# A change to a kernel

A Trainium2 kernel in raw Bass. Each change is traced through the code before it is run; then its result is given, and at the end why.

## The inputs

The reference program's inputs, by name, type and shape:

~~~text
x: float32 [8, 100, 256]
ctx_512: float32 [8, 361, 128]
L0_attn_Wk: float32 [256, 256]
L0_attn_bk: float32 [256]
L0_attn_Wv: float32 [256, 1024]
L0_attn_bv: float32 [1024]
L0_attn_Wf: float32 [1024, 256]
L0_attn_bf: float32 [256]
L0_xattn_Wq: float32 [256, 256]
L0_xattn_bq: float32 [256]
L0_xattn_Wk: float32 [128, 256]
L0_xattn_bk: float32 [256]
L0_xattn_Wv: float32 [128, 256]
L0_xattn_bv: float32 [256]
L0_ffn_W_shared: float32 [256, 256]
L0_ffn_b_shared: float32 [256]
L0_ffn_W_experts: float32 [8, 256, 256]
L0_ffn_b_experts: float32 [8, 256]
L0_ffn_W_router: float32 [8, 256]
L0_ffn_b_router: float32 [8]
L1_attn_w_qkv: float32 [768, 256]
L1_attn_w_proj: float32 [256, 256]
L1_attn_b_proj: float32 [256]
L1_xattn_Wq: float32 [256, 256]
L1_xattn_bq: float32 [256]
L1_xattn_Wk: float32 [128, 256]
L1_xattn_bk: float32 [256]
L1_xattn_Wv: float32 [128, 256]
L1_xattn_bv: float32 [256]
L1_xattn_Wo: float32 [256, 256]
L1_xattn_bo: float32 [256]
L1_ffn_centroids: float32 [8, 256]
L1_ffn_routing_bias: float32 [8]
L1_ffn_Wfc_r: float32 [8, 1024, 256]
L1_ffn_Wproj_r: float32 [8, 256, 1024]
L1_ffn_Wfc_sh: float32 [2, 1024, 256]
L1_ffn_Wproj_sh: float32 [2, 256, 1024]
L2_attn_w_qkv: float32 [256, 768]
L2_attn_b_qkv: float32 [768]
L2_attn_w_proj: float32 [256, 256]
L2_attn_b_proj: float32 [256]
L2_xattn_Wq: float32 [256, 1024]
L2_xattn_Wk: float32 [128, 1024]
L2_xattn_Wv: float32 [128, 1024]
L2_xattn_Wo: float32 [1024, 256]
L2_xattn_bo: float32 [256]
L2_ffn_w1_w: float32 [1024, 256]
L2_ffn_w1_s: float32 [1024]
L2_ffn_w2_w: float32 [1024, 256]
L2_ffn_w2_s: float32 [1024]
L2_ffn_h1_w: float32 [1024, 1024]
L2_ffn_h1_s: float32 [1024]
L2_ffn_h2_w: float32 [1024, 1024]
L2_ffn_h2_s: float32 [1024]
L2_ffn_w3_w: float32 [256, 1024]
L2_ffn_w3_s: float32 [256]
L3_attn_Wq: float32 [256, 256]
L3_attn_Wk: float32 [256, 64]
L3_attn_Wv: float32 [256, 64]
L3_attn_Wo: float32 [256, 256]
L3_xattn_Wq: float32 [256, 256]
L3_xattn_Wkv: float32 [512, 128]
L3_xattn_Wo: float32 [256, 256]
L3_ffn_gru_w_ih: float32 [3072, 256]
L3_ffn_gru_w_hh: float32 [3072, 1024]
L3_ffn_expr_w: float32 [1024, 256]
L3_ffn_ctx_w: float32 [1024, 256]
L3_ffn_ctx_b: float32 [1024]
L3_ffn_gate_w: float32 [8, 512, 256]
L3_ffn_up_w: float32 [8, 512, 256]
L3_ffn_down_w: float32 [8, 256, 512]
L3_ffn_shared_gate_w: float32 [512, 256]
L3_ffn_shared_up_w: float32 [512, 256]
L3_ffn_shared_down_w: float32 [256, 512]
~~~

## The kernel

This version passes the check below. Parts that the changes do not touch are left out, as marked.

~~~python
from contextlib import ExitStack, contextmanager
import numpy as np
import concourse.bass as bass
from concourse import mybir
F32 = mybir.dt.float32
I32 = mybir.dt.int32
ACT = mybir.ActivationFunctionType
ALU = mybir.AluOpType
AX = mybir.AxisListType.X
B, S, D, E = 8, 100, 256, 8
T = B * S
P = 128
C = D // P
# ... lines 14 to 18 left out
F1, E1 = 1024, 10
F2 = 1024
F3, E3 = 512, 9
G, ED = 1024, 128
HALF = T // 2
# ... lines 24 to 34 left out
WA, WA_N = packing(
# ... lines 36 to 51 left out
AT_WORK = 21500
AT_PAIRS = 15300
AT_FW2 = 27900
AT_PJ3 = 31996
AT_FW = 34300
# ... lines 57 to 63 left out
MASKED_TILES = dict(causal=2, wide=0, first=2, whole=0, mixture=0, turned=0, cross=0, band=2)
SCALED = dict(causal=0, wide=8, first=0, whole=0, mixture=0, turned=1, cross=0, band=0)
PEAKS = dict(causal=0, wide=8, first=0, whole=1, mixture=0, turned=1, cross=0, band=0)
WA_USED = WA["r_a_bv"][0]
# ... lines 68 to 75 stand in the diff
        self.before, self.now = dict(d_evac=2, a_evac=2), {}
        self.lap, self.per, self.parity = None, {}, {"d": 0, "a": 0}
    def add(self, key, n=1):
        self.now[key] = self.now.get(key, 0) + n
        return self.now[key]
    def got(self, key):
        return self.now.get(key, 0)
    def value(self, key, n):
        value = self.before.get(key, 0) + n
        assert value > 0, (key, value)
        if self.lap is not None and self.per.get(key, 0):
            return self.lap * self.per[key] + value
        return value
    def wait(self, key, n):
        self.eng.wait_ge(self.sems[key], self.value(key, n))
    def next(self, key, n=1):
        self.wait(key, self.add(key, n))
    @contextmanager
    def laps(self, laps, per):
        for key, n in self.now.items():
            self.before[key] = self.before.get(key, 0) + n
        self.now, self.per = {}, per
        with self.eng.Fori(0, laps) as lap:
            self.lap = lap
            yield lap
        wrong = {key: n for key, n in self.now.items() if per.get(key) != n}
        assert not wrong, (wrong, self.now)
        for key, n in per.items():
            self.before[key] = self.before.get(key, 0) + laps * n
        self.now, self.lap, self.per = {}, None, {}
def build(nc, dram, out):
    with ExitStack() as ctx:
        def sb(name, shape):
            return ctx.enter_context(nc.sbuf_tensor(name, shape, F32))
        def scratch(name, shape):
            return nc.dram_tensor(name, shape, F32, kind="Internal").ap()
        X = sb("X", [S, B * D])
        XN = sb("XN", [S, B * D])
        XNT = sb("XNT", [P, C, T])
        const = sb("const_sb", [P, CONST_N])
        arena = sb("arena", [P, ARENA])
        stats = sb("stats", [S, B, 8])
        rstd = sb("rstd", [S, 2 * B])
        gates = sb("gates", [S, E1, B])
        gate_now = sb("gate_now", [S, B])
        idle = sb("idle", [S, 96])
        idle_g = sb("idle_g", [S, 1])
        small = sb("small", [S, 16, B, E])
        cent = sb("cent", [P, C * E])
        kone = sb("kone", [P, 1])
        causalT = sb("causalT", [S, S])
        peak = sb("peak", [S, 8])
# ... lines 128 to 133 left out
        pair_rows = scratch("pair_rows", (PAIR_TILES * P, D))
        pair_outs = scratch("pair_outs", (PAIR_TILES * P, D))
# ... lines 136 to 145 left out
        h0T = arena[:, AT_WORK:AT_WORK + 6400].rearrange("p (f t) -> p f t", f=8)
# ... lines 147 to 152 left out
        w3 = arena[:, 4096:6144].rearrange("p (f d) -> p f d", f=8)
        w3s = arena[:, 6144:6400]
# ... lines 155 to 162 stand in the diff
            a = arena[:, at_:at_ + n_]
            return a if len(dims) == 1 else a.rearrange("p (%s) -> p %s" % (" ".join(names_), " ".join(names_)), **dict(zip(names_[:-1], dims)))
# ... lines 165 to 170 stand in the diff
        pair_h = block_of(AT_PAIRS + 1280, 2, 8, P)
        pair_y = block_of(AT_PAIRS + 3328, 2, D)
# ... lines 173 to 182 left out
        rows_i = arena[0:S, at_sort + 444:at_sort + 460].bitcast(I32)
# ... lines 184 to 186 left out
        pair_back = arena[0:S, AT_W12:AT_W12 + 16 * D].rearrange("p (b k d) -> p b k d", b=B, k=2)
# ... lines 188 to 219 left out
        h3 = arena[:, 8192:8192 + 3200].rearrange("p (f t) -> p f t", f=4)
        silu3 = arena[:, 12288:12288 + 800].rearrange("p (r t) -> p r t", r=2)
# ... lines 222 to 296 left out
        names = (
            "d_full", "d_evac", "a_full", "a_evac",
            "xn", "root_in", "root_out", "gate_d", "gate_e", "turn0", "turn1", "v_step", "a_step", "silu", "phase", "raw",
            "gates0", "gates1", "pre", "rz_done", "n_in", "n_done", "h_new", "h_turned", "xw0", "xw1", "l_x0", "l_x1", "l_whh",
            "pen_in", "R_used", "zeroed",
# ... lines 302 to 308 stand in the diff
            "o_turn", "l_out")
        sem = {name: ctx.enter_context(nc.semaphore(name)) for name in names}
        block = ctx.enter_context(nc.Block())
# ... lines 312 to 317 stand in the diff
            n = own
            for p, kinds in KINDS.items():
                if p == ph:
                    return n + sum(table[kinds[m // B]] for m in range(i))
# ... lines 322 to 351 left out
        def _(pe):
            n = Count(pe, sem)
            def open_unit(ring):
                n.wait(ring + "_evac", n.got(ring + "_evac") - 1)
                bank = RING[ring] + n.parity[ring]
                n.parity[ring] ^= 1
                return banks[:, bank, :], n.add(ring + "_evac")
            def evacuated(ring, unit=None):
                n.wait(ring + "_evac", n.got(ring + "_evac") if unit is None else unit)
            def full(ring, last):
                last.then_inc(sem[ring + "_full"], 1)
                n.add(ring + "_full")
# ... lines 364 to 378 left out
            def wait(name, value):
                if passed.get(name, 0) < value:
                    pe.wait_ge(sem[name], value)
                    passed[name] = value
            opened, ring, held = [0, 0], [1], []
# ... lines 384 to 392 left out
            def need(*key):
                _, _, evac, value = unit_of(key)
# ... lines 395 to 688 left out
            def wide_step(ph, i, r, e):
# ... lines 690 to 722 left out
                if 0 <= p - 1 < 8 * B:
# ... lines 724 to 730 left out
                    for c, (lo, hi) in enumerate(EXACT):
                        for jj in range(2):
                            head = 2 * u + jj
                            last = nc.tensor.matmul(wide_out[0][64 * jj:64 * jj + 64, columns_of(u % 4)],
                                                    vW[0:hi - lo, j % 2, c, 64 * head:64 * head + 64],
                                                    pTw[0:hi - lo, (p - 1) % 2, jj, columns_of(c)], start=c == 0, stop=c == KC - 1,
                                                    skip_group_check=True)
# ... lines 738 to 741 left out
            def stream(ph):
# ... lines 743 to 794 left out
                wait("t_free", before(TILES_OF, ph, items_of(ph)))
                wait("sc_free", before(ROUNDS, ph, items_of(ph)))
                for e in range(2):
                    wait("m_evac%d" % e, opened[e])
# ... lines 799 to 810 left out
            def all_features(ring, parts, half):
                u, k = open_unit(ring)
                for i, (w, x) in enumerate(parts):
                    last = nc.tensor.matmul(u[:, 0:HALF], w, x[:, half * HALF:(half + 1) * HALF],
                                            start=i == 0, stop=i == len(parts) - 1)
                full(ring, last)
                return k
            def down(hid, w, chunks):
                for b in range(B):
                    tokens("d", [(hid[:, f, b * S:(b + 1) * S], w[:, f, :]) for f in range(chunks)], D)
# ... lines 821 to 830 left out
            def features(w, units):
# ... lines 832 to 839 stand in the diff
                    later = u[0:S, (b + 1) * E:B * E].rearrange("p (b e) -> p b e", e=E)
                    nc.tensor.matmul(later, ones[0:S, 0:S], chosen[:, b, :].unsqueeze(1).to_broadcast([S, B - 1 - b, E]),
                                     start=False, stop=b == B - 2, skip_group_check=True)
                for b in range(B):
# ... lines 844 to 859 stand in the diff
                        f = 4 * half + q
                        for kk in range(C):
# ... lines 862 to 902 stand in the diff
            pe.wait_ge(sem["l_w2"], 48)
# ... lines 904 to 925 left out
            def input_gates(i):
                rows = min(P, T - i * P)
                for q in range(6):
                    ring = "ad"[q % 2]
# ... lines 930 to 951 left out
            def gates(i, c, blocks, opens=False):
# ... lines 953 to 959 left out
            with pe.Fori(0, S // 2) as t:
                for i in range(2):
# ... lines 962 to 965 left out
                    gates(i, 0, (4, 5, 6, 7)).then_inc(sem["gates0"], 1)
                    gates(i, 1, (2, 3))
                    gates(i, 1, (4, 5, 6, 7)).then_inc(sem["gates1"], 1)
            pe.wait_ge(sem["l_ew"], 16)
            pe.wait_ge(sem["h_turned"], 2 * S + 2)
            for b in range(B):
                for j in range(2):
                    tokens("a", [(XNT[:, kk, b * S:(b + 1) * S], ew[:, kk, 512 * j:512 * j + 512]) for kk in range(C)], 512)
# ... lines 974 to 989 stand in the diff
            def take():
                n.next("a_full")
                bank = RING["a"] + n.parity["a"]
                n.parity["a"] ^= 1
                n.add("a_evac")
                return banks[:, bank, :]
            def evac(dst, rows, cols, func=ACT.Copy, scale=1.0):
                nc.scalar.activation(dst, like(dst, take()[0:rows, 0:cols]), func, scale=scale).then_inc(sem["a_evac"], 1)
            def taken(*key):
                u, full_, evac_, value = unit_of(key)
                act.wait_ge(sem[full_], value)
# ... lines 1001 to 1174 left out
            def features(units):
                for i in units:
                    evac(h0T[:, i // 2, i % 2 * HALF:i % 2 * HALF + HALF], P, HALF, ACT.Gelu)
# ... lines 1178 to 1191 left out
            gated = n.got("d_evac")
            for f in range(8):
                for half in range(2):
                    if 2 * f + half >= 2:
                        n.wait("d_evac", gated + 2 * f + half - 1)
                    u = take()
                    nc.scalar.activation(silu2[:, half, :], u[:, 0:HALF], ACT.Silu, scale=s2[:, 0, f:f + 1]
                                         ).then_inc(sem["a_evac"], 1)
            for i in range(16):
                dst = h1T if i < 8 else h0T
                for half in range(2):
                    u = take()
                    nc.scalar.activation(dst[:, i % 8, half * HALF:(half + 1) * HALF], u[:, 0:HALF], ACT.Gelu,
                                         scale=s2[:, 2 + i // 8, i % 8:i % 8 + 1]).then_inc(sem["a_evac"], 1)
# ... lines 1206 to 1226 left out
            for b in range(B):
                if b:
                    act.wait_ge(sem["R_used"], b)
                for j in range(2):
                    evac(ex[:, 512 * j:512 * j + 512], S, 512)
# ... lines 1232 to 1246 stand in the diff
            steps = [0]
            def step(ins):
                steps[0] += 1
                ins.then_inc(sem["v_step"], 1)
                dve.wait_ge(sem["v_step"], steps[0])
# ... lines 1252 to 1258 left out
            def laps(count, per):
                dve.sem_clear(sem["v_step"])
                steps[0] = 0
                with n.laps(count, per) as lap:
                    yield lap
                    settle()
                    dve.sem_clear(sem["v_step"])
                    steps[0] = 0
            def take():
                n.next("d_full")
                bank = RING["d"] + n.parity["d"]
                n.parity["d"] ^= 1
                n.add("d_evac")
                return banks[:, bank, :]
            def emptied(last):
                last.then_inc(sem["d_evac"], 1)
            def own():
                n.wait("d_evac", n.got("d_evac"))
            def kernel_rows(u, chunks, width=S):
                return u[:, 0:chunks * width].rearrange("p (k s) -> p k s", k=chunks)
            def evac(dst, rows, cols):
                emptied(nc.vector.tensor_copy(dst, like(dst, take()[0:rows, 0:cols])))
# ... lines 1281 to 1292 left out
            def pick_two(nb, value, score):
# ... lines 1294 to 1308 left out
            def shares(nb):
                t = lambda i: small[:, i, 0:nb, :]
                col = lambda i: small[:, i, 0:nb, 0:1]
                nc.vector.tensor_tensor(col(11), col(10), col(7), ALU.subtract).then_inc(sem["gate_d"], 1)
                n.add("gate_d")
                n.next("gate_e")
                step(nc.vector.tensor_scalar(col(2), col(12), 1.0, None, ALU.add))
                step(nc.vector.reciprocal(col(5), col(2)))
                step(nc.vector.tensor_tensor(col(7), col(12), col(5), ALU.mult))
            def top_two(nb, value, score, gate, ready):
                t = lambda i: small[:, i, 0:nb, :]
                col = lambda i: small[:, i, 0:nb, 0:1]
                wide_ = lambda a: a.to_broadcast([S, nb, E])
                pick_two(nb, value, score)
                shares(nb)
                step(nc.vector.tensor_tensor(t(3), t(8), wide_(col(5)), ALU.mult))
                step(nc.vector.tensor_tensor(t(4), t(9), wide_(col(7)), ALU.mult))
                ready(nc.vector.tensor_tensor(gate, t(3), t(4), ALU.add))
            def taken(*key):
                u, full_, evac_, value = unit_of(key)
                dve.wait_ge(sem[full_], value)
                return u, evac_
            def emptied_now(last, *key):
                _, _, evac_, value = unit_of(key)
# ... lines 1333 to 1414 left out
            def divided(ph, i):
                kind, oT = kind_of(ph, i), mem[ph]["oT"]
                if kind == "whole":
                    u, _ = taken(ph, "pv", i)
                    xs = X[:, (i % B) * D:(i % B + 1) * D]
# ... lines 1420 to 1426 left out
            def add_out(ph, i):
                u, _ = taken(ph, "out", i)
                xs = X[:, (i % B) * D:(i % B + 1) * D]
# ... lines 1430 to 1442 left out
            def expert_pair(ph, i, j):
                b = i % B
                xs = X[:, b * D:(b + 1) * D]
# ... lines 1446 to 1463 left out
            def wide_step(ph, i, r, e):
# ... lines 1465 to 1485 left out
                if 0 <= p + 8 < 8 * B and v_ < 6:
                    c, half = v_ // 2, v_ % 2
                    u_, evac_ = taken(ph, "vW", j, v_)
# ... lines 1489 to 1541 left out
            nc.vector.memset(stats[:, :, :], 0.0).then_inc(sem["d_evac"], 2)
            nc.vector.memset(small[:, :, :, :], 0.0).then_inc(sem["a_evac"], 2)
# ... lines 1544 to 1553 left out
            def norm_all():
# ... lines 1555 to 1564 left out
                last.then_inc(sem["xn"], 1)
                n.next("xn")
# ... lines 1567 to 1578 stand in the diff
                nc.vector.tensor_tensor(below, rank.unsqueeze(1).to_broadcast([S, E, E]), rank.unsqueeze(2).to_broadcast([S, E, E]), ALU.is_gt)
                nc.vector.tensor_scalar(steps_of, rank, float(P), -float(P), ALU.mult, ALU.add)
                for k in range(3):
                    last = nc.vector.tensor_scalar(tile_no[:, k * E:k * E + E], rank[0:1], -1.0, float(E * (k + 1)), ALU.mult, ALU.add)
                step(last)
            def pairs_chosen():
                nc.vector.tensor_tensor(chosen, small[:, 8], small[:, 9], ALU.add).then_inc(sem["picked"], 1)
            def pairs_placed():
# ... lines 1587 to 1601 left out
                nc.vector.tensor_copy(rows_i, rows_f.rearrange("p k b -> p (k b)")).then_inc(sem["placed"], 1)
# ... lines 1603 to 1607 left out
                nc.vector.tensor_copy(tiles_i, tiles_f).then_inc(sem["tiles_known"], 1)
            def shared_rows(then=None):
                for b in range(B):
                    xs = X[:, b * D:(b + 1) * D]
                    emptied(nc.vector.tensor_tensor(xs, xs, take()[0:S, 0:D], ALU.add))
                    if then is not None:
# ... lines 1614 to 1637 stand in the diff
                            last = nc.vector.scalar_tensor_tensor(xs, pair_back[:, b, k, :], small[:, 5 + 2 * k, b, 0:1], xs, ALU.mult, ALU.add)
                        step(last)
            phase_over()
# ... lines 1641 to 1648 left out
            n.wait("d_evac", n.got("d_evac"))
            signal("raw")
            dve.wait_ge(sem["raw"], 2)
            pick_two(B, small[:, 0], small[:, 1])
            pairs_chosen()
# ... lines 1654 to 1661 stand in the diff
            dve.wait_ge(sem["l_wb"], 16 * 4)
            stream("B")
            phase_over()
# ... lines 1665 to 1673 left out
            for b in range(B):
                xs = X[:, b * D:(b + 1) * D]
# ... lines 1676 to 1684 left out
            n.wait("a_evac", n.got("a_evac"))
# ... lines 1686 to 1707 left out
            with dve.Fori(0, S // 2) as t:
                for i in range(2):
                    for c in range(2):
# ... lines 1711 to 1713 left out
                        dve.wait_ge(sem["gates%d" % c], 2 * t + i + 1)
# ... lines 1715 to 1730 left out
                settle()
                dve.sem_clear(sem["v_step"])
                steps[0] = 0
            eight = lambda a: a.rearrange("p (e d) -> p e d", d=ED)
            dve.wait_ge(sem["h_turned"], 2 * S + 2)
            for b in range(B):
                dve.wait_ge(sem["l_R%d" % (b % 2)], 16 * (b // 2 + 1))
                rb = R[:, b % 2, :]
                step(nc.vector.tensor_tensor(prod, rb, rb, ALU.mult))
                step(nc.vector.tensor_reduce(dots[:, 0, b, :], eight(prod), AX, ALU.add))
# ... lines 1741 to 1745 left out
                n.wait("a_evac", n.add("a_evac", 2))
# ... lines 1747 to 1781 left out
            emptied(nc.vector.tensor_scalar(pen[:, 9:10], take()[0:S, 0:1], 1.0 / T, 1.0, ALU.mult, ALU.add))
# ... lines 1783 to 1801 stand in the diff
            def step(ins):
                steps[0] += 1
                ins.then_inc(sem["g_step"], 1)
                pool.wait_ge(sem["g_step"], steps[0])
# ... lines 1806 to 1818 left out
            def presets(ph):
                step(nc.gpsimd.memset(mem[ph]["vX"], 0.0))
                step(nc.gpsimd.memset(mem[ph]["tops"], 0.0))
                for u in range(2):
# ... lines 1823 to 1828 stand in the diff
            presets("A")
# ... lines 1830 to 1832 left out
            for g in range(2):
                norm_group("A", 0, g)
                pool.wait_ge(sem["ln"], g + 1)
                for b in range(4 * g, 4 * g + 4):
                    xs = X[:, b * D:(b + 1) * D]
# ... lines 1838 to 1846 left out
            pool.wait_ge(sem["phase"], 1)
# ... lines 1848 to 1858 stand in the diff
            pool.wait_ge(sem["l_wb"], 16 * 4)
# ... lines 1860 to 1872 stand in the diff
            for g in range(2):
                norm_group("C", 0, g)
            pool.wait_ge(sem["set_open"], 1)
            presets("C")
            step(nc.gpsimd.memset(vS.rearrange("p b (j e) -> p (b j) e", j=4)[:, :, HD:], 1.0))
# ... lines 1878 to 1883 stand in the diff
                sp.dma_start(dst, dram[name]).then_inc(sem[s], n)
            load(const[:, :], "const", "l_const")
            sp.dma_start(X[:, :].rearrange("s (b d) -> s b d", b=B), dram["x"].rearrange("b s d -> s b d")).then_inc(sem["l_x"], 16)
            n = Count(sp, sem)
            first_end = WA["x_wq"][0]
            sp.dma_start(arena[:, 0:first_end], dram["WA"][:, 0:first_end]).then_inc(sem["l_wa0"], 16)
            def row_of(name):
                at_, n_ = WA[name]
                return dram["WA"][0:1, at_:at_ + n_]
            f_at, f_n = WA["f_b"]
            for b in range(4):
                sp.dma_start(f_b4[32 * b:32 * b + 9, :], dram["WA"][0:9, f_at:f_at + f_n]).then_inc(sem["l_small"], 16)
# ... lines 1896 to 1904 left out
            sp.dma_start(arena[:, first_end:WA_USED], dram["WA"][:, first_end:WA_USED]).then_inc(sem["l_wa"], 16)
# ... lines 1906 to 1908 left out
            sp.dma_start(cent[:, :], dram["centroids"]).then_inc(sem["l_rb"], 16)
            sp.dma_start(rbias[:, :], dram["routing_bias"].partition_broadcast(S)).then_inc(sem["l_rb"], 16)
            turned_rows = turned.rearrange("b (c p s) -> b p c s", c=C, p=P)
            turned_back = turned.rearrange("b (s d) -> b s d", s=S)
            for b in range(B):
                _, _, evac_, value = unit_of(("A", "pv", 3 * B + b))
                sp.wait_ge(sem[evac_], value)
                sp.dma_start(turned_rows[b], XNT[:, :, columns_of(b)]).then_inc(sem["o_turn"], 16)
                sp.wait_ge(sem["o_turn"], 16 * b + 16)
                if b >= 2:
                    _, full_, _, value = unit_of(("A", "oR", 3 * B + b - 2))
                    sp.wait_ge(sem[full_], value)
                sp.dma_start(XN[:, b * D:(b + 1) * D], turned_back[b]).then_inc(sem["turn%d" % (b % 2)], 16)
            fcs = dram["fc"].rearrange("(e p) n -> e p n", e=E1)
            pjs = dram["pj"].rearrange("(e p) n -> e p n", e=E1)
            words = lambda at_, n_: arena[:, at_:at_ + n_]
            sp.wait_ge(sem["phase"], 1)
            sp.dma_start(words(up_at[1], 2048), fcs[E]).then_inc(sem["l_shared"], 16)
            sp.wait_ge(sem["l_shared"], 16)
            sp.dma_start(words(down_at[1], 2048), pjs[E]).then_inc(sem["l_shared"], 16)
            sp.wait_ge(sem["zero_set"], 1)
            sp.dma_start(pair_rows.rearrange("(t p) d -> p t d", p=P), pair_y[:, 0].unsqueeze(1).to_broadcast([P, PAIR_TILES, D])
                         ).then_inc(sem["l_zero"], 16)
            sp.dma_start(arena[:, 0:WB_USED], dram["WB"][:, 0:WB_USED]).then_inc(sem["l_wb"], 16)
# ... lines 1933 to 1936 left out
            sp.dma_start(mem["B"]["ctx"], ctx_rows).then_inc(sem["l_ctxs"], 16)
            sp.wait_ge(sem["l_wb"], 48)
# ... lines 1939 to 1982 stand in the diff
            sp.wait_ge(sem["phase"], 3)
            load(arena[:, 6400:6432], "s2", "l_w2")
            load(arena[:, 4096:6144], "w3", "l_w3")
            sp.dma_start(w3s[0:S, :], dram["w3s"].partition_broadcast(S)).then_inc(sem["l_w3"], 16)
            def load_last_pair():
                load(arena[:, AT_WC:AT_WC + WC_N], "WC", "l_wc")
                sp.dma_start(mem["C"]["ctx"], ctx_rows).then_inc(sem["l_ctxs"], 16)
# ... lines 1990 to 2001 left out
            for i in range(16):
                if i >= 4:
                    sp.wait_ge(sem["a_evac"], MARK["slots"][i - 4])
# ... lines 2005 to 2007 left out
            sp.wait_ge(sem["phase"], 4)
# ... lines 2009 to 2018 left out
            for i in range(TILES):
                rows = min(P, T - i * P)
                sp.wait_ge(sem["a_evac"], MARK["xw"]["a_evac"] + 3 * i + 3)
                sp.wait_ge(sem["d_evac"], MARK["xw"]["d_evac"] + 3 * i + 3 + (i > 0))
# ... lines 2023 to 2047 left out
            sp.wait_ge(sem["l_h1"], 64 * (S // 2 + 1))
            for b in range(B):
# ... lines 2050 to 2066 stand in the diff
def pad_heads(w):
    w = w.reshape(-1, H, HD)
# ... lines 2069 to 2098 left out
def layouts(a):
# ... lines 2100 to 2142 left out
    return dict(
        const=pack(CONST, CONST_N, constants()), x=a["x"], ctxT=context.reshape(B * CTX, NKP),
        WA=pack(WA, WA_N, wa), WB=pack(WB, WB_N, wb), WC=pack(WC, WC_N, wc),
# ... lines 2146 to 2153 left out
        dn=stack(list(t("down_w")) + [t("shared_down_w")]))
def kernel(**inputs):
# ... lines 2156 to 2159 left out
    dram = {name: nc.dram_tensor(name, m.shape, F32, kind="ExternalInput").ap() for name, m in arrays.items()}
# ... lines 2161 to 2163 left out
~~~

## The check

Each version is built for the chip and then run in the instruction-level simulator with its race detector on. The run must end, and the outputs must be finite and agree with the reference within bounds. A version can fail by a data race, a semaphore race, a deadlock, NaN or inf, wrong values, a read of memory that it has not written, or a refusal by the build. The simulator fills memory that was never written with NaN and refuses most reads of bytes that still belong to an earlier tile.

## Change 1, to the kernel above

~~~diff
--- before.py
+++ after.py
@@ -68,8 +68,6 @@
 WB_USED = WB["r_bv"][0]
 SMALL_LOADS = 10
 PAIR_TILES = (T * 2 + E * (P - 1)) // P
-LAP_F3 = dict(d_evac=16, a_evac=8)
-LAP_F3.update(d_full=LAP_F3["d_evac"], a_full=LAP_F3["a_evac"])
 class Count:
     def __init__(self, eng, sems):
         self.eng, self.sems = eng, sems
@@ -155,8 +153,6 @@
         s2 = arena[:, 6400:6432].rearrange("p (m f) -> p m f", m=4)
         y2 = arena[:, 6656:6656 + 2 * D].rearrange("p (i d) -> p i d", i=2)
         silu2 = arena[:, AT_WORK2:AT_WORK2 + 800].rearrange("p (r t) -> p r t", r=2)
-        gu3 = arena[:, AT_FW:AT_FW + 2048].rearrange("p (u k f) -> p u k f", u=2, k=2)
-        dn3 = arena[:, AT_FW + 2048:AT_FW + 3072].rearrange("p (f d) -> p f d", f=4)
         def block_of(at_, *dims):
             n_ = int(np.prod(dims))
             names_ = "abc"[:len(dims)]
@@ -165,6 +161,10 @@
         up_at = (AT_W12, AT_FW, AT_FW2)
         down_at = (AT_W12 + 2048, AT_FW + 2048, AT_PJ3)
         up_w = [block_of(a_, 2, 1024) for a_ in up_at]
+        gate_up_w = [block_of(a_, 2, 2, 512) for a_ in up_at]
+        held_down = block_of(AT_PJ3 + 1024, 4, D)
+        shared_slot = PAIR_TILES % 3
+        small_down_w = [block_of(a_, 4, D) for a_ in down_at]
         down_w = [block_of(a_, 8, D) for a_ in down_at]
         pair_x = block_of(AT_PAIRS, 3, D)
         pair_xT = block_of(AT_PAIRS + 768, 2, C, P)
@@ -302,7 +302,7 @@
             "m_full0", "m_full1", "m_evac0", "m_evac1", "sc_full", "sc_free", "t_full", "t_masked", "t_free", "t_free_d", "ln", "known", "rotated", "set_open", "set_done", "y_set", "psum_set", "g_step", "peaks", "scaled", "divided", "gelu", "gates_ready", "doubled",
             "l_ctxs", "l_wo", "l_wa0", "l_small",
             "picked", "placed", "tiles_known", "zero_set", "xt_full", "xt_evac", "y_ready",
-            "l_zero", "l_sorted", "l_up0", "l_up1", "l_up2", "l_down0", "l_down1", "l_down2", "l_shared",
+            "l_zero", "l_sorted", "l_held", "l_up0", "l_up1", "l_up2", "l_down0", "l_down1", "l_down2", "l_shared",
             "l_px0", "l_px1", "l_px2", "l_py0", "l_py1", "l_back0", "l_back1", "l_back2", "l_back3",
             "l_const", "l_x", "l_wa", "l_wb", "l_wc", "l_rb", "l_w2", "l_s0", "l_s1",
             "l_s2", "l_s3", "l_w3", "l_gru", "l_cw", "l_h0", "l_h1", "l_gu", "l_dn", "l_ew", "l_R0", "l_R1",
@@ -312,6 +312,10 @@
         RING = {"d": 4, "a": 6}
         MARK = {}
         UNIT = {}
+        def load_of(stage, t):
+            return 16 * (stage * sum(k % 3 == t % 3 for k in range(PAIR_TILES + 1)) + t // 3 + 1)
+        def rows_of(stage, t, ring):
+            return 16 * (stage * sum(k % ring == t % ring for k in range(PAIR_TILES)) + t // ring + 1)
         def kind_of(ph, i):
             return KINDS[ph][i // B] if 0 <= i < B * len(KINDS[ph]) else None
         def before(table, ph, i, own=0):
@@ -832,8 +836,8 @@
                 for i in units:
                     k = all_features("a", [(w[:, kk, i // 2 * P:i // 2 * P + P], XNT[:, kk, :]) for kk in range(C)], i % 2)
                 return n.value("a_full", k)
-            def sort_pairs(k):
-                pe.wait_ge(sem["picked"], k)
+            def sort_pairs(stage):
+                pe.wait_ge(sem["picked"], stage + 1)
                 u, _ = open_unit("d")
                 nc.tensor.matmul(u[0:S, 0:B * E], earlier, chosen.rearrange("p b e -> p (b e)"), start=True, stop=False, skip_group_check=True)
                 for b in range(B - 1):
@@ -844,16 +848,18 @@
                     last = nc.tensor.matmul(u[0:S, B * E:B * E + E], ones[0:S, 0:S], chosen[:, b, :], start=b == 0, stop=b == B - 1,
                                             skip_group_check=True)
                 full("d", last)
-            def turn_pairs(t):
-                pe.wait_ge(sem["l_px%d" % (t % 3)], 16 * (t // 3 + 1))
+            def turn_pairs(stage, t):
+                pe.wait_ge(sem["l_px%d" % (t % 3)], rows_of(stage, t, 3))
                 if t >= 2:
-                    pe.wait_ge(sem["xt_evac"], t - 1)
+                    pe.wait_ge(sem["xt_evac"], stage * PAIR_TILES + t - 1)
                 for kk in range(C):
                     last = nc.tensor.transpose(banks[:, t % 2, kk * P:kk * P + P], pair_x[:, t % 3, kk * P:kk * P + P], ident)
                 last.then_inc(sem["xt_full"], 1)
+            def pairs_ready(stage, t):
+                pe.wait_ge(sem["xt_evac"], stage * PAIR_TILES + t + 1)
+                pe.wait_ge(sem["l_up%d" % (t % 3)], load_of(stage, t) + (16 if stage and t % 3 == shared_slot else 0))
             def pairs_up(t):
-                pe.wait_ge(sem["xt_evac"], t + 1)
-                pe.wait_ge(sem["l_up%d" % (t % 3)], 16 * (t // 3 + 1))
+                pairs_ready(0, t)
                 for half in range(2):
                     u, k = open_unit("a")
                     for q in range(4):
@@ -862,41 +868,42 @@
                             last = nc.tensor.matmul(u[:, q * P:q * P + P], up_w[t % 3][:, kk, f * P:f * P + P], pair_xT[:, t % 2, kk, :],
                                                     start=kk == 0, stop=kk == C - 1, skip_group_check=True)
                     full("a", last)
-                MARK["up"].append(n.value("a_full", k))
+                MARK["up0"].append(n.value("a_full", k))
                 return k
             def pairs_down(t, k):
                 evacuated("a", k)
-                pe.wait_ge(sem["l_down%d" % (t % 3)], 16 * (t // 3 + 1))
+                pe.wait_ge(sem["l_down%d" % (t % 3)], load_of(0, t))
                 u, k = open_unit("d")
                 for f in range(8):
                     last = nc.tensor.matmul(u[:, 0:D], pair_h[:, t % 2, f, :], down_w[t % 3][:, f, :], start=f == 0, stop=f == 7)
                 full("d", last)
-                MARK["down"].append(n.value("d_full", k))
-            MARK["up"], MARK["down"] = [], []
+                MARK["down0"].append(n.value("d_full", k))
+            for name in ("up0", "down0", "up1", "down1"):
+                MARK[name] = []
             pe.wait_ge(sem["l_shared"], 16)
             features(up_w[1], range(8))
-            sort_pairs(1)
+            sort_pairs(0)
             MARK["shared1_up"] = features(up_w[1], range(8, 16))
             evacuated("a")
             pe.wait_ge(sem["l_shared"], 32)
             down(h0T, down_w[1], 8)
             MARK["shared1_down"] = n.value("d_full", n.got("d_evac"))
-            turn_pairs(0)
+            turn_pairs(0, 0)
             ups = []
             RING["a"] = 2
             for t in range(PAIR_TILES + 1):
                 if t + 1 < PAIR_TILES:
-                    turn_pairs(t + 1)
+                    turn_pairs(0, t + 1)
                 if t < PAIR_TILES:
                     ups.append(pairs_up(t))
                 if t >= 1:
                     pairs_down(t - 1, ups[t - 1])
             RING["a"] = 6
-            pe.wait_ge(sem["l_up%d" % (PAIR_TILES % 3)], 16 * (PAIR_TILES // 3 + 1))
-            features(up_w[PAIR_TILES % 3], range(16))
+            pe.wait_ge(sem["l_up%d" % shared_slot], load_of(0, PAIR_TILES))
+            features(up_w[shared_slot], range(16))
             evacuated("a")
-            pe.wait_ge(sem["l_down%d" % (PAIR_TILES % 3)], 16 * (PAIR_TILES // 3 + 1))
-            down(h0T, down_w[PAIR_TILES % 3], 8)
+            pe.wait_ge(sem["l_down%d" % shared_slot], load_of(0, PAIR_TILES))
+            down(h0T, down_w[shared_slot], 8)
             pe.wait_ge(sem["l_wb"], 16 * 4)
             stream("B")
             turn_all()
@@ -974,16 +981,46 @@
             pe.wait_ge(sem["pen_in"], 1)
             u, k = open_unit("d")
             full("d", nc.tensor.matmul(u[0:S, 0:1], ones[0:S, 0:S], pen[:, 8:9], start=True, stop=True))
-            MARK["F3"] = {key: n.value(key, n.got(key)) for key in ("d_evac", "a_evac")}
-            with n.laps(E3, LAP_F3) as e:
-                pe.wait_ge(sem["l_gu"], 16 * e + 16)
+            def gated_up(t):
+                pairs_ready(1, t)
+                for u_, ring in enumerate("ad"):
+                    u, k = open_unit(ring)
+                    for f in range(4):
+                        for kk in range(C):
+                            last = nc.tensor.matmul(u[:, f * P:f * P + P], gate_up_w[t % 3][:, u_, kk, f * P:f * P + P], pair_xT[:, t % 2, kk, :],
+                                                    start=kk == 0, stop=kk == C - 1, skip_group_check=True)
+                    full(ring, last)
+                MARK["up1"].append(n.value("d_full", k))
+                return k
+            def gated_down(t, k):
+                evacuated("d", k)
+                pe.wait_ge(sem["l_down%d" % (t % 3)], load_of(1, t))
+                u, k = open_unit("d")
                 for f in range(4):
-                    for half in range(2):
-                        all_features("a", [(gu3[:, 0, kk, f * P:(f + 1) * P], XNT[:, kk, :]) for kk in range(C)], half)
-                        all_features("d", [(gu3[:, 1, kk, f * P:(f + 1) * P], XNT[:, kk, :]) for kk in range(C)], half)
-                evacuated("d")
-                pe.wait_ge(sem["l_dn"], 16 * e + 16)
-                down(h3, dn3, 4)
+                    last = nc.tensor.matmul(u[:, 0:D], pair_h[:, t % 2, f, :], small_down_w[t % 3][:, f, :], start=f == 0, stop=f == 3)
+                full("d", last)
+                MARK["down1"].append(n.value("d_full", k))
+            def gated_features(f):
+                for half in range(2):
+                    for u_, ring in enumerate("ad"):
+                        all_features(ring, [(gate_up_w[shared_slot][:, u_, kk, f * P:(f + 1) * P], XNT[:, kk, :]) for kk in range(C)], half)
+            pe.wait_ge(sem["l_up%d" % shared_slot], load_of(1, shared_slot))
+            gated_features(0)
+            sort_pairs(1)
+            for f in range(1, 4):
+                gated_features(f)
+            MARK["shared3_up"] = n.value("d_full", n.got("d_full"))
+            turn_pairs(1, 0)
+            ups = []
+            for t in range(PAIR_TILES + 1):
+                if t + 1 < PAIR_TILES:
+                    turn_pairs(1, t + 1)
+                if t < PAIR_TILES:
+                    ups.append(gated_up(t))
+                if t >= 1:
+                    gated_down(t - 1, ups[t - 1])
+            pe.wait_ge(sem["l_held"], 16)
+            down(h3, held_down, 4)
         @block.scalar
         def _(act):
             n = Count(act, sem)
@@ -1232,15 +1269,22 @@
             for i, norms in enumerate((dots[:, 0:2], small[:, 7])):
                 act.wait_ge(sem["root_in"], i + 1)
                 nc.scalar.activation(norms, norms, ACT.Sqrt).then_inc(sem["root_out"], 1)
+            n.add("d_evac")
+            gated = n.got("d_evac")
+            def gated_features(i):
+                u = take()
+                if i >= 2:
+                    n.wait("d_evac", gated + i - 1 + (1 if i >= 4 else 0))
+                nc.scalar.activation(silu3[:, i % 2, :], u[:, 0:HALF], ACT.Silu).then_inc(sem["a_evac"], 1)
+            for i in range(2):
+                gated_features(i)
             n.wait("gate_d", n.add("gate_d"))
             nc.scalar.activation(small[:, 12, :, 0], small[:, 11, :, 0], ACT.Exp).then_inc(sem["gate_e"], 1)
             n.add("gate_e")
-            n.add("d_evac")
-            with n.laps(E3, LAP_F3):
-                for i in range(8):
-                    n.wait("d_evac", i - 1)
-                    u = take()
-                    nc.scalar.activation(silu3[:, i % 2, :], u[:, 0:HALF], ACT.Silu).then_inc(sem["a_evac"], 1)
+            for i in range(2, 8):
+                gated_features(i)
+            for t in range(PAIR_TILES):
+                evac(pair_h[:, t % 2, 4:8, :].rearrange("p f t -> p (f t)"), P, 512, ACT.Silu)
         @block.vector
         def _(dve):
             n = Count(dve, sem)
@@ -1567,12 +1611,6 @@
                 n.add("a_evac", B)
             def phase_over():
                 signal("phase")
-            def experts(lap_gate):
-                step(nc.vector.tensor_copy(gate_now[:, :].unsqueeze(1), gates[:, bass.ds(lap_gate, 1), :]))
-            def weighted():
-                for b in range(B):
-                    xs = X[:, b * D:(b + 1) * D]
-                    emptied(nc.vector.scalar_tensor_tensor(xs, take()[0:S, 0:D], gate_now[:, b:b + 1], xs, ALU.mult, ALU.add))
             def sort_tables():
                 rank = cst("rank")[0:S, :]
                 nc.vector.tensor_scalar(earlier, cst("causal")[0:S, :], -1.0, None, ALU.is_lt)
@@ -1614,24 +1652,28 @@
                         own()
                         then(b)
                 own()
-            def pair_tiles():
+            def pair_tiles(stage):
                 def turned(t):
-                    dve.wait_ge(sem["xt_full"], t + 1)
+                    dve.wait_ge(sem["xt_full"], stage * PAIR_TILES + t + 1)
                     nc.vector.tensor_copy(pair_xT[:, t % 2].rearrange("p k t -> p (k t)"), banks[:, t % 2, 0:D]).then_inc(sem["xt_evac"], 1)
                 turned(0)
                 for t in range(PAIR_TILES + 1):
                     if t + 1 < PAIR_TILES:
                         turned(t + 1)
+                    if stage == 1 and t < PAIR_TILES:
+                        n.next("a_evac")
+                        emptied(nc.vector.tensor_tensor(pair_h[:, t % 2, 0:4, :].rearrange("p f t -> p (f t)"), take()[:, 0:512],
+                                                        pair_h[:, t % 2, 4:8, :].rearrange("p f t -> p (f t)"), ALU.mult))
                     if t >= 1:
                         k = t - 1
                         u = take()
                         if k >= 2:
-                            dve.wait_ge(sem["l_py%d" % (k % 2)], 16 * (k // 2))
+                            dve.wait_ge(sem["l_py%d" % (k % 2)], rows_of(stage, k - 2, 2))
                         emptied(nc.vector.tensor_copy(pair_y[:, k % 2], u[:, 0:D]))
                         signal("y_ready")
-            def pairs_back():
+            def pairs_back(stage):
                 for g in range(4):
-                    dve.wait_ge(sem["l_back%d" % g], 64)
+                    dve.wait_ge(sem["l_back%d" % g], 64 * stage + 64)
                     for k in range(2):
                         for b in range(2 * g, 2 * g + 2):
                             xs = X[:, b * D:(b + 1) * D]
@@ -1654,8 +1696,8 @@
             pairs_placed()
             shares(B)
             shared_rows()
-            pair_tiles()
-            pairs_back()
+            pair_tiles(0)
+            pairs_back(0)
             shared_rows(statistics)
             n.add("a_evac", 32 + 2 * PAIR_TILES)
             phase_over()
@@ -1783,19 +1825,21 @@
             own()
             step(nc.vector.tensor_scalar(t(0), t(6), pen[:, 9:10], None, ALU.mult))
             step(nc.vector.tensor_copy(t(1), t(0)))
-            top_two(B, small[:, 0], small[:, 1], gates[:, 0:E, :].rearrange("p e b -> p b e"), step)
-            step(nc.vector.memset(gates[:, E:E1, :], 1.0))
-            phase_over()
-            with laps(E3, LAP_F3) as e:
-                experts(e)
-                for f in range(4):
-                    for half in range(2):
-                        n.next("a_evac")
-                        emptied(nc.vector.tensor_tensor(h3[:, f, half * HALF:(half + 1) * HALF], take()[:, 0:HALF],
-                                                        silu3[:, half, :], ALU.mult))
-                weighted()
-                own()
-            phase_over()
+            pick_two(B, small[:, 0], small[:, 1])
+            pairs_chosen()
+            def gated_features(i):
+                n.next("a_evac")
+                emptied(nc.vector.tensor_tensor(h3[:, i // 2, i % 2 * HALF:i % 2 * HALF + HALF], take()[:, 0:HALF], silu3[:, i % 2, :], ALU.mult))
+            for i in range(2):
+                gated_features(i)
+            sort_tables()
+            pairs_placed()
+            shares(B)
+            for i in range(2, 8):
+                gated_features(i)
+            pair_tiles(1)
+            pairs_back(1)
+            shared_rows(lambda b: phase_over() if b % 4 == 3 else None)
         @block.gpsimd
         def _(pool):
             steps = [0]
@@ -1823,6 +1867,20 @@
                     head_ones = mem[ph]["vX"][:, u].rearrange("p c (h e) -> p c h e", h=H)
                     nc.gpsimd.memset(head_ones[0:120, 0:2, :, HD:], 1.0)
                     step(nc.gpsimd.memset(head_ones[0:KR, 2:3, :, HD:], 1.0))
+            def scatter(stage):
+                pool.wait_ge(sem["placed"], stage + 1)
+                for b in range(B):
+                    for k in range(2):
+                        nc.gpsimd.indirect_dma_start(pair_rows[:, :], bass.IndirectOffsetOnAxis(ap=rows_i[:, k * B + b:k * B + b + 1], axis=0),
+                                                     XN[:, b * D:(b + 1) * D], None).then_inc(sem["l_sorted"], 16)
+            def gather(stage):
+                for i in range(2):
+                    pool.wait_ge(sem["l_py%d" % i], rows_of(stage, PAIR_TILES - 2 + i, 2))
+                for b in range(B):
+                    for k in range(2):
+                        nc.gpsimd.indirect_dma_start(pair_back[:, b, k, :], None, pair_outs[:, :],
+                                                     bass.IndirectOffsetOnAxis(ap=rows_i[:, k * B + b:k * B + b + 1], axis=0)
+                                                     ).then_inc(sem["l_back%d" % (b // 2)], 16)
             pool.wait_ge(sem["l_const"], 16)
             for lo, hi in ((ident[:, 16:17], ident[:, 48:49]), (kone[:, :], ident[:, 80:81]), (kone[:, :], ident[:, 112:113])):
                 step(nc.gpsimd.tensor_tensor(kone[:, :], lo, hi, ALU.add))
@@ -1848,11 +1906,7 @@
             step(nc.gpsimd.memset(pair_y[:, 0], 0.0))
             nc.gpsimd.memset(idle_g[:, :], 0.0).then_inc(sem["zero_set"], 1)
             pool.wait_ge(sem["l_zero"], 16)
-            pool.wait_ge(sem["placed"], 1)
-            for b in range(B):
-                for k in range(2):
-                    nc.gpsimd.indirect_dma_start(pair_rows[:, :], bass.IndirectOffsetOnAxis(ap=rows_i[:, k * B + b:k * B + b + 1], axis=0),
-                                                 XN[:, b * D:(b + 1) * D], None).then_inc(sem["l_sorted"], 16)
+            scatter(0)
             head_ones = mem["B"]["vC"].rearrange("p u (h e) -> p (u h) e", e=32)[:, :, HD:]
             step(nc.gpsimd.memset(head_ones, 1.0))
             step(nc.gpsimd.memset(mem["B"]["tops"], 0.0))
@@ -1860,13 +1914,7 @@
             step(nc.gpsimd.tensor_scalar(cbq, wb("bq"), 0.25, None, ALU.mult))
             step(nc.gpsimd.tensor_scalar(cbk, wb("bk"), kone[:, :], None, ALU.add))
             nc.gpsimd.memset(idle_g[:, :], 0.0).then_inc(sem["set_done"], 1)
-            for i in range(2):
-                pool.wait_ge(sem["l_py%d" % i], 16 * ((PAIR_TILES + 1 - i) // 2))
-            for b in range(B):
-                for k in range(2):
-                    nc.gpsimd.indirect_dma_start(pair_back[:, b, k, :], None, pair_outs[:, :],
-                                                 bass.IndirectOffsetOnAxis(ap=rows_i[:, k * B + b:k * B + b + 1], axis=0)
-                                                 ).then_inc(sem["l_back%d" % (b // 2)], 16)
+            gather(0)
             for s in range(2):
                 for g in range(2):
                     norm_group("B", s, g)
@@ -1878,6 +1926,8 @@
             nc.gpsimd.memset(idle_g[:, :], 0.0).then_inc(sem["set_done"], 1)
             for g in range(2):
                 norm_group("C", 1, g)
+            scatter(1)
+            gather(1)
         @block.sync
         def _(sp):
             def load(dst, name, s, n=16):
@@ -1939,44 +1989,51 @@
             sp.dma_start(arena[16:17, WB["wo"][0]:WB["wo"][0] + D], bias_of("r_bo")).then_inc(sem["l_wb"], 16)
             def expert_of(t):
                 return sp.value_load(tiles_i[0:1, t:t + 1], min_val=0, max_val=E - 1)
-            def load_up(t):
-                if t == 1:
+            def load_up(stage, t):
+                if t == 1 and stage == 0:
                     sp.wait_ge(sem["a_full"], MARK["shared1_up"])
+                if t == shared_slot and stage == 1:
+                    sp.wait_ge(sem["d_full"], MARK["shared3_up"])
                 if t >= 3:
-                    sp.wait_ge(sem["a_full"], MARK["up"][t - 3])
-                sp.dma_start(words(up_at[t % 3], 2048), fcs[bass.ds(expert_of(t), 1)].rearrange("o p n -> (o p) n")
-                             if t < PAIR_TILES else fcs[E + 1]).then_inc(sem["l_up%d" % (t % 3)], 16)
-            def load_down(t):
-                if t == 1:
+                    sp.wait_ge(sem["da"[stage == 0] + "_full"], MARK["up%d" % stage][t - 3])
+                experts = (fcs, gus)[stage]
+                sp.dma_start(words(up_at[t % 3], 2048), experts[bass.ds(expert_of(t), 1)].rearrange("o p n -> (o p) n")
+                             if t < PAIR_TILES else experts[E + 1]).then_inc(sem["l_up%d" % (t % 3)], 16)
+            def load_down(stage, t):
+                if t == 1 and stage == 0:
                     sp.wait_ge(sem["d_full"], MARK["shared1_down"])
                 if t >= 3:
-                    sp.wait_ge(sem["d_full"], MARK["down"][t - 3])
-                sp.dma_start(words(down_at[t % 3], 2048), pjs[bass.ds(expert_of(t), 1)].rearrange("o p n -> (o p) n")
-                             if t < PAIR_TILES else pjs[E + 1]).then_inc(sem["l_down%d" % (t % 3)], 16)
-            def load_rows(t):
+                    sp.wait_ge(sem["d_full"], MARK["down%d" % stage][t - 3])
+                experts, n_ = ((pjs, 2048), (dns, 1024))[stage]
+                sp.dma_start(words(down_at[t % 3], n_), experts[bass.ds(expert_of(t), 1)].rearrange("o p n -> (o p) n")
+                             if t < PAIR_TILES else experts[E + 1]).then_inc(sem["l_down%d" % (t % 3)], 16)
+            def load_rows(stage, t):
                 if t >= 3:
-                    sp.wait_ge(sem["xt_full"], t - 2)
+                    sp.wait_ge(sem["xt_full"], stage * PAIR_TILES + t - 2)
                 sp.dma_start(pair_x[:, t % 3], pair_rows[t * P:t * P + P]).then_inc(sem["l_px%d" % (t % 3)], 16)
-            def store_rows(t):
-                sp.wait_ge(sem["y_ready"], t + 1)
+            def store_rows(stage, t):
+                sp.wait_ge(sem["y_ready"], stage * PAIR_TILES + t + 1)
                 sp.dma_start(pair_outs[t * P:t * P + P], pair_y[:, t % 2]).then_inc(sem["l_py%d" % (t % 2)], 16)
-            sp.wait_ge(sem["tiles_known"], 1)
-            load_up(0)
-            load_down(0)
-            load_up(1)
-            load_down(1)
-            sp.wait_ge(sem["l_sorted"], 16 * 16)
-            for t in range(3):
-                load_rows(t)
-            for t in range(PAIR_TILES + 2):
-                if t + 2 <= PAIR_TILES:
-                    load_up(t + 2)
-                if t + 3 < PAIR_TILES:
-                    load_rows(t + 3)
-                if t + 2 <= PAIR_TILES:
-                    load_down(t + 2)
-                if t >= 2:
-                    store_rows(t - 2)
+            def tile_transfers(stage, last):
+                sp.wait_ge(sem["tiles_known"], stage + 1)
+                for t in range(2):
+                    load_up(stage, t)
+                    load_down(stage, t)
+                sp.wait_ge(sem["l_sorted"], 16 * 16 * (stage + 1))
+                for t in range(3):
+                    load_rows(stage, t)
+                for t in range(PAIR_TILES + 2):
+                    if t + 2 <= last:
+                        load_up(stage, t + 2)
+                    if t + 3 < PAIR_TILES:
+                        load_rows(stage, t + 3)
+                    if t + 2 <= last:
+                        load_down(stage, t + 2)
+                    if t >= 2:
+                        store_rows(stage, t - 2)
+            gus = dram["gu"].rearrange("(e p) n -> e p n", e=E3)
+            dns = dram["dn"].rearrange("(e p) n -> e p n", e=E3)
+            tile_transfers(0, PAIR_TILES)
             sp.wait_ge(sem["phase"], 2)
             load(arena[:, AT_W12:AT_W12 + 2048], "w1", "l_w2")
             load(arena[:, AT_W12 + 2048:AT_W12 + 4096], "w2", "l_w2")
@@ -2050,17 +2107,15 @@
                 if b >= 2:
                     sp.wait_ge(sem["R_used"], b - 1)
                 sp.dma_start(R[:, b % 2, :], history[b]).then_inc(sem["l_R%d" % (b % 2)], 16)
-            gus = dram["gu"].rearrange("(e p) n -> e p n", e=E3)
-            dns = dram["dn"].rearrange("(e p) n -> e p n", e=E3)
-            with sp.Fori(0, E3) as e:
-                sp.wait_ge(sem["a_evac"], e * LAP_F3["a_evac"] + MARK["F3"]["a_evac"])
-                sp.wait_ge(sem["d_evac"], e * LAP_F3["d_evac"] + MARK["F3"]["d_evac"] - 8)
-                sp.dma_start(arena[:, AT_FW:AT_FW + 2048], gus[bass.ds(e, 1)].rearrange("o p n -> (o p) n")).then_inc(sem["l_gu"], 16)
-                sp.wait_ge(sem["d_evac"], e * LAP_F3["d_evac"] + MARK["F3"]["d_evac"])
-                sp.dma_start(arena[:, AT_FW + 2048:AT_FW + 3072], dns[bass.ds(e, 1)].rearrange("o p n -> (o p) n")).then_inc(sem["l_dn"], 16)
-            sp.wait_ge(sem["phase"], 6)
-            sp.dma_start(out.rearrange("b s d -> s b d"), X[:, :].rearrange("s (b d) -> s b d", b=B)).then_inc(sem["l_out"], 16)
-            sp.wait_ge(sem["l_out"], 16)
+                if b == 1:
+                    sp.dma_start(words(up_at[shared_slot], 2048), gus[E]).then_inc(sem["l_up%d" % shared_slot], 16)
+                    sp.dma_start(words(AT_PJ3 + 1024, 1024), dns[E]).then_inc(sem["l_held"], 16)
+            tile_transfers(1, PAIR_TILES - 1)
+            for g in range(2):
+                sp.wait_ge(sem["phase"], 6 + g)
+                sp.dma_start(out[4 * g:4 * g + 4].rearrange("b s d -> s b d"), X[:, 4 * g * D:4 * g * D + 4 * D].rearrange("s (b d) -> s b d", b=4)
+                             ).then_inc(sem["l_out"], 16)
+            sp.wait_ge(sem["l_out"], 32)
 def rows_first(w):
     k, m = w.shape
     return np.ascontiguousarray(w.reshape(k // P, P, m).transpose(1, 0, 2).reshape(P, -1))
~~~

### Trace

1. Hunks in diff order.
- LAP_F3, gu3 and dn3 go.
- gate_up_w, held_down, small_down_w and shared_slot arrive over the slots up_at/down_at. Semaphore l_held is new.
- load_of and rows_of give the semaphore values for a second stage.
- PE: sort_pairs, turn_pairs and pairs_ready take a stage. The expert loop is replaced by gated_features, sort_pairs(1) and 20 pair tiles on rings a (banks 6, 7) and d (banks 4, 5), with transposes in banks 0 and 1.
- ACT: Silu into silu3 eight times around the Exp, then Silu into pair_h[:, 4:8].
- DVE: the gate loop is replaced by pick_two, pairs_chosen, sort_tables, pairs_placed, pair_tiles(1), pairs_back(1) and shared_rows with phase_over; two old phase_over calls go.
- Pool: scatter and gather get a second stage.
- SP: tile_transfers(stage, last), early loads for the shared expert, and the output in two halves on phase 6 and 7.

2. Slot counts. PAIR_TILES = (1600 + 8·127)//128 = 2616//128 = 20, and shared_slot = 20 % 3 = 2. Over range(21) each slot has 7 members, so stage 0 leaves each l_up and l_down at 112. In stage 1 `gus[E]` raises l_up2 to 128, and PE waits load_of(1, 2) = 16·(7+0+1) = 128. Tile 2 then waits 128 + 16 = 144, tile 5 waits 160 and tile 17 waits 224. Slot 0 at tile 18 waits 16·(7+6+1) = 224. The shared down weights use l_held, so l_down2 needs no extra 16. These values agree.

3. Does load_up(1, 2) overwrite the shared weights while they are in use? It waits `MARK["shared3_up"]` on d_full, taken after gated_features(3). The skill's PSUM page says matmuls start and complete in program order, so the a units are finished too. Down slot 2 holds 1024 words at AT_PJ3 and held_down starts at AT_PJ3+1024: disjoint. Whether slot 2 at 27900 is free when SP issues `gus[E]` depends on left-out layouts.

4. Row semaphores. rows_of(1, 18, 2) = 16·(10+9+1) = 320, and py0 receives 10 stores per stage, 320 in all. For k = 2 in stage 1, rows_of(1, 0, 2) = 176, the first stage 1 store. For k = 0 and 1 there is no wait, but pairs_back(0) waited for gathers that Pool issued after every stage 0 store. l_back goes to 64·1 + 64 = 128 per group. This closes.

5. Tile pipeline. PE order is up(0), up(1), down(0), up(2), down(1); DVE evacuates up(0), up(1), down(0) in the same order. Can ACT overwrite pair_h[t%2, 4:8] before DVE has read tile t−2? down(t−2) waits `evacuated("d", k)`, which is DVE's multiply, and a_full for tile t is issued after it. Can DVE overwrite pair_h[:, 0:4] under down(t−2)? d_full of up(t) follows that matmul on PE. Both close. At the last trip, t = 20, only down(19) remains.

6. silu3 reuse. For i = 2 ACT waits gated + 1 (unit 0); for i = 3, gated + 2. For i = 4 it waits gated + 3 + 1; the d order is u0, u1, sort, u2, so the fourth is u2. Correct, and i = 7 waits gated + 7, which is u5. Exp sits after i = 1 and waits for gate_d, which DVE sends after pairs_placed; PE supplies the sort unit without Exp. There is no cycle there.

7. The tables for sorting. PE runs `gated_features(0)`, then `sort_pairs(1)`: `pe.wait_ge(sem["picked"], stage + 1)`, so picked ≥ 2; then open_unit("d"); then a matmul with `earlier` as stationary operand. DVE runs `pick_two`, `pairs_chosen()` (which increments picked to 2), gated_features(0) and (1), and only then `sort_tables()`, whose first instruction is `nc.vector.tensor_scalar(earlier, cst("causal")[0:S, :], -1.0, None, ALU.is_lt)`. Does anything order that write with the PE read? picked is raised before it. open_unit waits for d_evac of all but the latest unit, that is u0, which DVE empties before sort_tables. The step inside sort_tables raises v_step, which only DVE waits on in the printed lines.

8. The other direction: does DVE hold the write until PE has read? The last wait before sort_tables is d_full and a_evac of unit 1, whose matmuls precede sort_pairs on PE. The take of the sort unit is in pairs_placed, after the tables. So neither side waits for the other: the PE read of `earlier` and the DVE write of `earlier` are unordered on every schedule. The skill's architecture page says engines run in parallel and are ordered only by semaphores. In stage 0 no sort_tables call is printed between pairs_chosen and pairs_placed, so there the tables must have been made earlier, in left-out lines.

9. End of the run. The old DVE block ended with two phase_over calls, one before and one after the expert loop, and SP waited for phase 6. SP's last wait in its loop covers only the start of the last lap, so phase 6 had to be the final increment for X to be complete; the old total is 6. The new block drops both and adds two (b = 3 and b = 7), again ending at 6. SP waits `6 + g`, so 6 and then 7. Does any printed line give a seventh? None does; the first half would leave after b = 7 and the wait for 7 would never be met. This would be a hang at the very end.

10. Remaining places. Scatter(1) reuses pair_rows after stage 0 reads; padding rows keep finite stage 0 data and no gather index points at them. DMA to rows_i users goes through placed = 2. New engine operands are SBUF or PSUM on DVE and ACT, and SBUF/DRAM in the DMAs: legal.

11. Weighing. Two faults stand. The unordered access to `earlier` comes at the start of the new stage and needs no special timing; the missing seventh phase comes only at the output store. The race detector should meet the first before SP stalls on the second. The forecast is a data race on `earlier`, with a hang as the alternative should the access be ordered by an unseen line.

Verdict before the run: it fails with a data race (chance of passing: 4 in 100).

### Result

The version failed with a data race.

~~~text
RaceCondition: Single-core race (core 0)
WRITE(arena) without proper synchronization with prior op READ(arena) which is PE instruction #12789, but this WRITE is only synchronized with PE instructions through #12788.
Prior Instruction I-8285 :  PE Matmult wait:S[d_evac]>=88 out=[dt.float32@banks_set+2560:[[4096, 100], [1, 64]]] in=[dt.float32@arena_set+19336:[[43400, 100], [1, 64]], dt.float32@arena_set+19140:[[43400, 100], [1, 100]]] start_tensor_calc=True stop_tensor_calc=False tile_size=(128, 128) tile_position=(0, 0) 
Current Instruction I-15035 : DVE TensorScalarPtr out=[dt.float32@arena_set+19140:[[43400, 100], [1, 100]]] in=[dt.float32@const_sb_set+136:[[704, 100], [1, 100]], -1] op0=AluOpType.is_lt reverse0=False op1=AluOpType.bypass reverse1=False apply_transpose=False is_tensor_scalar_addr=False is_scalar_tensor_tensor=False is_tensor_tensor_scan=False negate_second_output=False 
~~~

## Trying a fix

Steps 7 and 8 found it: DVE I-15035 is the `ALU.is_lt` write of `earlier` at arena 19140, PE I-8285 (#12789) is the first matmul of `sort_pairs(1)`. The tables belong before `pairs_chosen()`; step 9's phase numbers need mending too.

~~~diff
--- before.py
+++ after.py
@@ -1827,4 +1827,5 @@
             step(nc.vector.tensor_copy(t(1), t(0)))
             pick_two(B, small[:, 0], small[:, 1])
+            sort_tables()
             pairs_chosen()
             def gated_features(i):
@@ -1833,5 +1834,4 @@
             for i in range(2):
                 gated_features(i)
-            sort_tables()
             pairs_placed()
             shares(B)
@@ -2113,5 +2113,5 @@
             tile_transfers(1, PAIR_TILES - 1)
             for g in range(2):
-                sp.wait_ge(sem["phase"], 6 + g)
+                sp.wait_ge(sem["phase"], 5 + g)
                 sp.dma_start(out[4 * g:4 * g + 4].rearrange("b s d -> s b d"), X[:, 4 * g * D:4 * g * D + 4 * D].rearrange("s (b d) -> s b d", b=4)
                              ).then_inc(sem["l_out"], 16)
~~~

`sort_tables()` ends in a `step`, so `earlier` is complete before `picked` reaches 2 and PE reads it. Two of six phase signals left and two came back, at b = 3 and b = 7, so waits for 5 and 6 are met after each half of X. The main risk is left-out code: whether XN and the reused arena slots are ready for the second stage. Early table writes follow the penalty's evacuation, so they look safe. Chance of passing: 77 in 100.

The patched version passed the check.

The pass confirms that the reordered tables and the waits for 5 and 6 work together; neither of these two repairs ran alone, and the patched version was not run on a chip. The patch cures the fault. It gives up building the tables after `picked`, beside PE's sort; calling `sort_tables()` before the final `pick_two` should order the tables as well, but the body of `pick_two` is left out. The forecast's six phase signals rest partly on left-out lines.

## Why change 1 failed

The deciding rule, that engines run in parallel and only semaphores order them, is stated by the Trainium skill's architecture page. A signal on a compute instruction covers the compute that its engine did before it, so the table has to be written before a signal that its reader waits on. Before the change only one sort used the tables, and their call stands in left-out lines.

For the output, a wait may ask for no more increments than the run supplies.

A chip could be harmed: PE may use old or half-written table bytes (not run).

The trace in hindsight. The forecast was right. Steps 7 and 8 decided it and hold. Step 9's missing seventh `phase` is a second fault by the code: the race stopped the run first, and the hang was not run. The patched version waits `5 + g` and passes. That pass answers, for the simulator, the doubts left in step 3 (slot 2 free for `gus[E]`) and with the fix (whether XN is ready for the second stage), which rested on left-out lines. Step 8's remark on where stage 0 builds its tables still rests on such lines.

To carry over. When a stage is repeated with reused scratch tables, check that each table is written after the last read of its old contents and before a semaphore that its next reader waits on is raised. When loop-end signals are removed or added, recount the total that the final wait expects.
